# A change to a kernel

A Trainium2 kernel in raw Bass. Each change is traced through the code before it is run; then its result is given, and at the end why.

## The inputs

From the reference program:

~~~python
kernel_name = 'mk_vit_tower_d1_tok_img768_r4_e5d518'
~~~

The reference program's inputs, by name, type and shape:

~~~text
x: float32 [16, 2, 128, 128]
L0_tok_proj_w: float32 [192, 512]
L0_tok_proj_b: float32 [192]
L0_tok_pos_emb: float32 [1, 64, 192]
L0_attn_in_proj_w: float32 [768, 192]
L0_attn_conv_w: float32 [384, 1, 4]
L0_attn_conv_b: float32 [384]
L0_attn_x_proj_w: float32 [80, 384]
L0_attn_dt_proj_w: float32 [384, 48]
L0_attn_dt_proj_b: float32 [384]
L0_attn_A_log: float32 [384, 16]
L0_attn_D: float32 [384]
L0_attn_out_proj_w: float32 [192, 384]
L0_attn_alpha: float32 [384]
L0_attn_feature_gating: float32 [384]
L0_ffn_gate_w: float32 [8, 192]
L0_ffn_w1: float32 [8, 512, 192]
L0_ffn_w2: float32 [8, 192, 512]
L0_ffn_w3: float32 [8, 512, 192]
L0_ffn_ws1: float32 [512, 192]
L0_ffn_ws2: float32 [192, 512]
L0_ffn_ws3: float32 [512, 192]
~~~

## The kernel

This version passes the check below. Parts that the changes do not touch are left out, as marked.

~~~python
import numpy as np
import concourse.bass as bass
import concourse.mybir as mybir
from concourse.alu_op_type import AluOpType as ALU
from contextlib import ExitStack
F32 = mybir.dt.float32
F32R = mybir.dt.float32r
I32 = mybir.dt.int32
U32 = mybir.dt.uint32
ACT = mybir.ActivationFunctionType
AX = mybir.AxisListType
B, C_IN, IMG, PATCH = 16, 2, 128, 16
S = (IMG // PATCH) ** 2
D = 192
DA, DB = 128, D - 128
PD = C_IN * PATCH * PATCH
PK = PD // 128
T = B * S
TT = T // 128
G = 2
GT = T // G
GB = B // G
TPG = TT // G
I = 384
IC = I // 128
N = 16
R = 48
K = 4
NQ = 4
NB = N // NQ
PAIRS = TPG // 2
SLICES = NB * PAIRS
UNIT = 2 * NQ * 128
# ... lines 34 to 39 stand in the diff
SLOT_TILES = (2 * T + E * 127) // 128
TILES = TT + SLOT_TILES
ROW = 2 * DA + 4
FIRST_EXPERT, WEIGHT, TOKEN = 2 * DA, 2 * DA + 1, 2 * DA + 3
EPS = 1e-5
PARAMS = K + 1 + 1 + N + 1 + 1 + 1
P_CW, P_CB, P_DTB, P_A, P_D, P_ALPHA, P_FG = 0, K, K + 1, K + 2, K + 2 + N, K + 3 + N, K + 4 + N
def program(nc, xT_d, projT_d, projb_d, pos_d, inT_d, par_d, xpT_d, dtT_d, outT_d, gateT_d, w13T_d, w2T_d, out_d):
    ctx = ExitStack()
    with ctx:
# ... lines 50 to 55 left out
        STAGE = 3
        front_at = -(-nc.sbuf_base // 32) * 32
        sb("front_memory", [128, 3584])
        at = [front_at]
        def place(name, shape, dt=F32):
            size = -(-4 * int(np.prod(shape[1:])) // 32) * 32
            t = nc.alloc_sbuf_tensor_at(name, shape, dt, offset=at[0])
            at[0] += size
            return t
# ... lines 65 to 67 left out
        xpT = place("xpT", [128, IC, XP])
# ... lines 69 to 72 left out
        at[0] = front_at
        raw = place("raw", [128, STAGE, 2 * HID])
        W13 = 3 * 2 * HID
        LATE = 37376
# ... lines 77 to 93 stand in the diff
        xs_low = place("xs_low", [128, 2, 2, 128], F32R)
        ysb = place("ysb", [128, 2, D])
# ... lines 96 to 103 left out
        par = sb("par", [128, IC, PARAMS])
        negA = sb("negA", [128, IC, N])
        diagD = sb("diagD", [128, IC, 128])
        outT = sb("outT", [128, IC, D])
        gateTa = sb("gateTa", [DA, E])
        gateTb = sb("gateTb", [DB, E])
        ident = sb("ident", [128, 128])
        ones = sb("ones", [128, 128])
        before = sb("before", [128, 128])
# ... lines 113 to 116 left out
        h0 = sb("h0", [128, TT, D])
        xn = sb("xn", [128, TT, ROW])
        stats = sb("stats", [128, TT, 6])
        mv = sb("mv", [128, TT, 2])
        veps = sb("veps", [128, TT])
        rstd = sb("rstd", [128, TT])
        xnT = sb("xnT", [128, 2, T])
        ssm_at = -(-nc.sbuf_base // 32) * 32
        ssm = sb("ssm", [XP, G, GT])
        at[0] = ssm_at
        lg = place("lg", [128, TT, E])
# ... lines 128 to 146 left out
        sg = sb("sg", [128, G, IC, GT])
# ... lines 148 to 150 left out
        at[0] = sg_at
# ... lines 152 to 154 left out
        assert at[0] <= sg_at + 4 * G * IC * GT
# ... lines 156 to 162 stand in the diff
        ld_pos = sem("ld_pos")
# ... lines 164 to 169 left out
        low_ok = sem("low_ok")
        ident_ok = sem("ident_ok")
# ... lines 172 to 177 left out
        aggr_ok = sem("aggr_ok")
# ... lines 179 to 181 left out
        xn_tr = sem("xn_tr")
        xnT_ok = sem("xnT_ok")
        in_mm = sem("in_mm")
        pads_ok = sem("pads_ok")
        hidden_ok = sem("hidden_ok")
        conv_ok = sem("conv_ok")
        h_ok = sem("h_ok")
# ... lines 189 to 193 left out
        bt_ok = sem("bt_ok")
        diag_pool = sem("diag_pool")
        diag_act = sem("diag_act")
        uT_mm = sem("uT_mm")
        uT_ok = sem("uT_ok")
        dt_mm = sem("dt_mm")
        dt_lin = sem("dt_lin")
        lnp_ok = sem("lnp_ok")
        expA_ok = sem("expA_ok")
        negA_ok = sem("negA_ok")
        diag_ok = sem("diag_ok")
        dt_ok = sem("dt_ok")
        u_ok = sem("u_ok")
        starts_ok = sem("starts_ok")
        decay_ok = sem("decay_ok")
        dbu_mm = sem("dbu_mm")
        scan_ok = sem("scan_ok")
        cs_ok = sem("cs_ok")
        nsum_mm = sem("nsum_mm")
        yT_ok = sem("yT_ok")
        ysum_mm = sem("ysum_mm")
        yevac = sem("yevac")
        y_ok = sem("y_ok")
        op_mm = sem("op_mm")
        h1_ok = sem("h1_ok")
        zero_ok = sem("zero_ok")
        zero_st = sem("zero_st")
# ... lines 221 to 244 left out
        token_ok = sem("token_ok")
# ... lines 246 to 252 stand in the diff
        def of_unit(n):
            return n // (IC * SLICES), n // SLICES % IC, n % SLICES
        def unit_banks(n):
            return ps[:, 2 * (n % 2):2 * (n % 2) + 2, :]
# ... lines 257 to 269 stand in the diff
            act.wait_ge(raw_ld[v % STAGE], raw_count(v))
            act.activation(w13[:, e, 2 * half, :], raw[:, v % STAGE, :], ACT.Copy).then_inc(high_ok, 1)
        def raw_count(v):
            return 16 * sum(1 + HALVES[x][1] for x in range(v % STAGE, v + 1, STAGE))
        def low_part(eng, v):
            e, half = HALVES[v]
            eng.wait_ge(high_ok, v + 1)
            wait(eng, low_ok, v)
            rows = slice(DB * half, 128)
            eng.tensor_tensor(w13[rows, e, 1 + half, :], raw[rows, v % STAGE, :],
                              w13[rows, e, 2 * half, :].bitcast(F32), ALU.subtract).then_inc(low_ok, 1)
# ... lines 281 to 301 left out
        def _(sp):
# ... lines 303 to 306 left out
            def load_half(v):
                e, half = HALVES[v]
                wait(sp, low_ok, v - STAGE + 1)
                if half == 0:
                    sp.dma_start(raw[:, v % STAGE, :], w13T_d[e, 0:DA, :]).then_inc(raw_ld[v % STAGE], 16)
                else:
                    for rows in (slice(0, DB), slice(DB, 128)):
                        sp.dma_start(raw[rows, v % STAGE, :], w13T_d[e, DA:D, :]).then_inc(raw_ld[v % STAGE], 16)
# ... lines 315 to 332 left out
            sp.wait_ge(c_st[1], 16 * NB)
            for z in range(NB):
                load_c(1, z)
            sp.wait_ge(dt_mm, IC * G)
# ... lines 337 to 347 stand in the diff
                sp.dma_start(xs[:, r, :], rows_v[n][:, 0:2 * DA]).then_inc(xs_ld[r], 16)
# ... lines 349 to 366 stand in the diff
            load_rows(4, 0)
            with sp.Fori(0, (SLOT_TILES - 5) // 2) as j:
                for n in range(5, 7):
                    load_rows(j * 2 + n, n % 2)
            sp.wait_ge(sum_st, 16 * SLOT_TILES)
        def inverse_deviation(pool, chain, n):
            pool.wait_ge(aggr_ok, n + 1)
            sl = slice(TPG * (n % G), TPG * (n % G) + TPG)
            chain(pool.tensor_scalar(veps[:, sl], mv[:, sl, 1], EPS, 1.0, ALU.add, ALU.mult))
            pool.tensor_tensor(rstd[:, sl], veps[:, sl], neghalf[:, :], ALU.pow).then_inc(rstd_ok, 1)
# ... lines 377 to 384 left out
        def _(pool):
            link = [0]
            def chain(ins):
                link[0] += 1
                ins.then_inc(pool_c, 1)
                pool.wait_ge(pool_c, link[0])
# ... lines 391 to 400 left out
            pool.tensor_copy(xn[:, :, TOKEN], token_i[:, 0:TT]).then_inc(ids_ok, 1)
            chain(pool.memset(zeros[:, :, :], 0.0))
            pool.tensor_copy(zeros[:, :, TOKEN], token_i[:, TT:TT + 1].to_broadcast([128, 4])).then_inc(zero_ok, 1)
            pool.wait_ge(ident_ok, 2)
# ... lines 405 to 411 stand in the diff
                        diagB[:, s, q, :, :], ident[:, :].unsqueeze(1).to_broadcast([128, NQ, 128]),
                        bT[:, 0, 2 * a + q, NQ * z:NQ * (z + 1)].unsqueeze(2).to_broadcast([128, NQ, 128]), ALU.mult)
# ... lines 414 to 429 stand in the diff
            for t in range(TT):
                for k in range(2):
                    pool.indirect_dma_start(
                        out=rows_d, out_offset=bass.IndirectOffsetOnAxis(ap=pos_i[:, k, t:t + 1], axis=0),
                        in_=xn[:, t, :], in_offset=None).then_inc(scat_st, 16)
# ... lines 435 to 449 left out
                    add_result(bass.ds(j * 2 + n, 1), j * 2 + (n + TT), n % 2)
# ... lines 451 to 459 stand in the diff
        def _(act):
            link = [0]
            def chain(ins):
                link[0] += 1
                ins.then_inc(act_c, 1)
                act.wait_ge(act_c, link[0])
# ... lines 466 to 476 left out
            act.dma_start(gateTb[:, :], gateT_d[DA:D, :]).then_inc(ld_mid, 16)
            act.wait_ge(zero_ok, 1)
            for z in range(0, SLOT_TILES, 4):
                end = min(z + 4, SLOT_TILES)
                act.dma_start(rows_v[z:end].rearrange("s p d -> p s d"), zeros[:, 0:end - z, :]).then_inc(zero_st, 16)
# ... lines 482 to 488 stand in the diff
                if m < IC:
                    act.activation(hp[:, g, m, :, K - 1:],
                                   ps[:, PROJ_BANK[n], :].rearrange("p (b s) -> p b s", b=GB),
                                   ACT.Copy).then_inc(hidden_ok, 1)
                else:
                    act.activation(sg[:, g, m - IC, :], ps[:, PROJ_BANK[n], :],
                                   ACT.Copy if g else ACT.Silu).then_inc(hidden_ok, 1)
            def dt_linear(g, i):
                act.wait_ge(dt_mm, IC * g + i + 1)
                x = ps[:, FBANK if g else 1 + i, :]
                act.activation(dt[:, g, i, :], x, ACT.Identity, bias=par[:, i, P_DTB:P_DTB + 1])
# ... lines 500 to 511 stand in the diff
                z, a = s // PAIRS, s % PAIRS
                for q in range(2):
                    for n in range(NQ):
                        c = NQ * z + n
                        last = act.activation(diagB[:, s, q, n, :], ident[:, :], ACT.Copy,
                                              scale=bT[:, g, 2 * a + q, c:c + 1])
                last.then_inc(diag_act, 1)
            def decays_of(k):
                g, i, z = k // (IC * NB), k // NB % IC, k % NB
                act.wait_ge(dt_ok, IC * g + i + 1)
                if k >= DBUF:
                    act.wait_ge(scan_ok, PAIRS * (k - DBUF + 1))
                for n in range(NQ):
                    c = NQ * z + n
                    last = act.activation(
                        decays[:, k % DBUF, :, :, n, :].rearrange("p a q (b s) -> p (a q) b s", b=2)[:, :, :, 1:],
                        dt[:, g, i, :].rearrange("p (a b s) -> p a b s", a=TPG, b=2)[:, :, :, 1:], ACT.Exp,
                        scale=negA[:, i, c:c + 1])
                last.then_inc(decay_ok, 1)
            def y_transposed(z):
                act.wait_ge(nsum_mm, SLICES * (z + 1))
                if z >= 2:
                    act.wait_ge(ysum_mm, z - 1)
                act.activation(yT(z), summed_banks(z), ACT.Copy).then_inc(yT_ok, 1)
# ... lines 536 to 542 left out
            for i in range(IC):
                conv_silu(i)
                projected(IC + i)
# ... lines 546 to 570 stand in the diff
                    dt_linear(1, k - 6)
                if k == 8:
                    dt_softplus(1)
                if k == 11:
                    act.wait_ge(bt_ok, 2)
                if 11 <= k < 15:
# ... lines 577 to 599 stand in the diff
                    source = xnT[:, :, 128 * s:128 * (s + 1)]
# ... lines 601 to 603 left out
                act.activation(xs_high[:, r, :, :], source, ACT.Copy).then_inc(x_high_ok, 1)
            def silu(s, r):
                act.wait_ge(up_a, s + 1)
                wait(act, hm_ok, s - 1)
                act.activation(sa[:, r, :], ps[:, r, :], ACT.Silu).then_inc(sa_ok, 1)
            def h_copy(s, r):
                act.wait_ge(hm_tr, s + 1)
# ... lines 611 to 623 stand in the diff
        @block.vector
        def _(dve):
            link = [0]
            def chain(ins):
# ... lines 628 to 647 stand in the diff
                    dve.tensor_scalar(xn[:, t, 0:D], h0[:, t, :], mv[:, t, 0:1], rstd[:, t:t + 1],
                                      ALU.subtract, ALU.mult).then_inc(xn_ok, 1)
                if n >= G:
                    dve.wait_ge(xn_ok, TPG * (n + 1))
                    tiles = slice(TPG * (n % G), TPG * (n % G) + TPG)
                    dve.tensor_copy(xn[:, tiles, D:2 * DA], xn[:, tiles, DA:D]).then_inc(ends_ok, 1)
# ... lines 654 to 659 stand in the diff
            summed_rows(0, embedded, h0_ok)
            summed_rows(1, embedded, h0_ok, (0, 0))
# ... lines 662 to 669 left out
            def scan_coefficients(g):
                dve.wait_ge(xp_mm, g + 1)
                dve.tensor_copy(ssm[:, g, :], ps[0:XP, FBANK if g else 0, :]).then_inc(ssm_ok, 1)
            def b_columns(g):
                dve.wait_ge(bt_mm, g + 1)
                dve.tensor_copy(bT[:, g, :, :], ps[:, FBANK if g else 0, 0:TPG * N].rearrange("p (a n) -> p a n", a=TPG)
# ... lines 676 to 682 stand in the diff
                    ins = dve.scalar_tensor_tensor(out, hp[:, g, i, :, k:k + S], par[:, i, P_CW + k:P_CW + k + 1],
                                                   out, ALU.mult, ALU.add)
                    if k == K - 1:
# ... lines 686 to 716 stand in the diff
                if n >= SLOTS:
                    dve.wait_ge(nsum_mm, n - SLOTS + 1)
                dve.tensor_tensor_scan(
                    states[:, n % SLOTS, :], decays[:, n // PAIRS % DBUF, n % PAIRS, :, :, :].rearrange("p q n s -> p (q n s)"),
                    unit_banks(n).rearrange("p b n -> p (b n)"), 0.0, ALU.mult, ALU.add).then_inc(scan_ok, 1)
            def gated_sum(z):
                g, i = z // IC, z % IC
                dve.wait_ge(ysum_mm, z + 1)
                dve.wait_ge(hidden_ok, 4 * IC + 1 if g else 3 * IC)
                dve.tensor_tensor(sg[:, g, i, :], ps[:, YBANK, :], sg[:, g, i, :], ALU.mult).then_inc(yevac, 1)
# ... lines 727 to 757 stand in the diff
                dve.wait_ge(lexp_ok, 1)
                chain(dve.tensor_reduce(red[:, 1, :], sc[:, :, :], AX.X, ALU.add))
# ... lines 760 to 767 left out
            def one_hots():
# ... lines 769 to 780 left out
            def token_weights():
# ... lines 782 to 789 left out
            def tile_counts():
# ... lines 791 to 815 left out
            def slot_weights():
# ... lines 817 to 841 left out
            def result(s, r):
# ... lines 843 to 849 left out
                n = slice(s - TT, s - TT + 1) if isinstance(s, int) else bass.ds(s + -TT, 1)
# ... lines 851 to 859 stand in the diff
        @block.tensor
# ... lines 861 to 876 stand in the diff
            for t in range(TT):
                if t <= TPG:
# ... lines 879 to 889 left out
            def project(n):
                g, m = ORDER[n]
                if n in PROJ_FREE:
                    pe.wait_ge(hidden_ok, PROJ_FREE[n])
                pe.matmul(ps[:, PROJ_BANK[n], :], inTa[:, 128 * m:128 * (m + 1)], xnT[:, 0, GT * g:GT * (g + 1)],
                          start=True, stop=False)
                pe.matmul(ps[:, PROJ_BANK[n], :], inTb[:, 128 * m:128 * (m + 1)], xnT[0:DB, 1, GT * g:GT * (g + 1)],
# ... lines 897 to 906 stand in the diff
                pe.wait_ge(ssm_ok, g + 1)
                rows = slice(ROW_B, ROW_B + N)
                for q in range(TPG):
                    last = pe.transpose(ps[:, FBANK if g else 0, N * q:N * (q + 1)], ssm[rows, g, 128 * q:128 * (q + 1)],
                                        ident[rows, rows])
# ... lines 912 to 918 stand in the diff
                    pe.wait_ge(ssm_ok, 1)
                pe.matmul(ps[:, FBANK if g else 1 + i, :], dtT[:, 128 * i:128 * (i + 1)], ssm[0:R, g, :],
                          start=True, stop=True).then_inc(dt_mm, 1)
            def u_transposes(g, i):
# ... lines 923 to 932 stand in the diff
            pe.wait_ge(ld_par, 48)
# ... lines 934 to 941 left out
            coefficients(0)
# ... lines 943 to 952 stand in the diff
                    pe.wait_ge(bt_ok, 1)
# ... lines 954 to 956 left out
                if s == 0:
# ... lines 958 to 968 stand in the diff
                                     diagB[:, s, q, :, :].rearrange("p n t -> p (n t)"), start=True, stop=True)
                last.then_inc(dbu_mm, 1)
            def summed(n):
                z, s = n // SLICES, n % SLICES
                pe.wait_ge(cs_ok, n + 1)
                if s == 0:
# ... lines 975 to 981 stand in the diff
# ... lines 982 to 987 left out
            def skip_and_sum(z):
                g, i = z // IC, z % IC
                if z:
# ... lines 991 to 1015 stand in the diff
                    if n == 26:
                        pe.wait_ge(uT_ok, IC * G)
# ... lines 1018 to 1041 stand in the diff
            def x_transposes(s, r):
# ... lines 1043 to 1072 left out
                last.then_inc(hm_tr, 1)
# ... lines 1074 to 1094 stand in the diff
                    pe.matmul(o, ones[:, :], mcum[:, :, :].rearrange("p e t -> p (e t)"), start=True, stop=True)
# ... lines 1096 to 1140 left out
~~~

## The check

Each version is built for the chip and then run in the instruction-level simulator with its race detector on. The run must end, and the outputs must be finite and agree with the reference within bounds. A version can fail by a data race, a semaphore race, a deadlock, NaN or inf, wrong values, a read of memory that it has not written, or a refusal by the build. The simulator fills memory that was never written with NaN and refuses most reads of bytes that still belong to an earlier tile.

## Change 1, to the kernel above

~~~diff
--- before.py
+++ after.py
@@ -34,6 +34,7 @@
 UNITS = G * IC * SLICES
 ROW_B, ROW_C, XP = 64, 96, 112
 SLOTS, DBUF = 4, 3
+POOL_SLICES = 5
 E = 8
 HID = 512
 HC = HID // 128
@@ -77,17 +78,20 @@
         late_at = -(-nc.sbuf_base // 32) * 32
         sb("late_memory", [128, LATE])
         at[0] = late_at
-        dt = place("dt", [128, G, IC, GT])
-        uT = place("uT", [128, G, IC, GT])
+        steps_and_inputs = place("dt_uT", [128, G, 2, IC, GT])
+        dt, uT = (steps_and_inputs[:, :, n, :, :] for n in range(2))
         diagB = place("diagB", [128, SLICES, 2, NQ, 128])
         decays = place("decays", [128, DBUF, 2, 2, NQ, 128])
-        h = place("h", [128, G, IC, GT])
         states = place("states", [128, SLOTS, UNIT])
+        u = place("u", [128, IC, GT])
+        hid1 = place("hidden1", [128, IC, GT])
+        w13_end = at[0]
+        hid = [place("hidden0", [128, IC, GT]), hid1]
         c_all = place("c_all", [128, SLICES, UNIT])
-        u = place("u", [128, IC, GT])
         assert at[0] <= late_at + 4 * LATE
         at[0] = late_at
         w13 = place("w13", [128, E + 1, 3, 2 * HID], F32R)
+        assert at[0] == w13_end
         w2 = place("w2", [128, E + 1, HC * D])
         xs = place("xs", [128, 2, 2 * DA])
         xs_high = place("xs_high", [128, 2, 2, 128], F32R)
@@ -156,7 +160,7 @@
         xT = c_all[:, :, :].rearrange("p s n -> p (s n)")[:, 0:PK * T].rearrange("p (k t) -> p k t", k=PK)
         hp = states[:, :, :].rearrange("p r n -> p (r n)")[:, 0:G * IC * GB * (S + K - 1)].rearrange(
             "p (g i b s) -> p g i b s", g=G, i=IC, b=GB)
-        zeros = uT[:, :, :, :].rearrange("p g i n -> p (g i n)")[:, 0:4 * ROW].rearrange("p (s d) -> p s d", s=4)
+        zeros = uT[:, 1, :, :].rearrange("p i n -> p (i n)")[:, 0:4 * ROW].rearrange("p (s d) -> p s d", s=4)
         ps = ctx.enter_context(nc.psum_tensor("ps", [128, 8, 512], F32))
         ld_x = [sem(f"ld_x{n}") for n in range(TPG + 1)]
         ld_proj = sem("ld_proj")
@@ -246,7 +250,8 @@
         add_start = sem("add_start")
         spare_st = sem("spare_st")
         sum_st = sem("sum_st")
-        OBANK = (0, 7)
+        def with_output_bank(t):
+            return ps[:, YBANK if t > TPG and t % 2 else FBANK, 0:D]
         ORDER = [(0, 0), (0, 1), (0, 2), (1, 0), (1, 1), (1, 2), (0, 3), (0, 4), (0, 5), (1, 3), (1, 4), (1, 5)]
         PROJ_BANK = [4, 5, 6, 7, 4, 5, 5, 6, 7, 7, 7, 7]
         YBANK, FBANK = 6, 7
@@ -257,13 +262,13 @@
         def summed_banks(z):
             return ps[:, 4 + z % 2, :]
         def yT(z):
-            return xnT[:, z % 2, 0:GT]
+            return xnT[:, z % 2, GT * (z // IC):GT * (z // IC + 1)]
         rows_v = rows_d.rearrange("(s p) d -> s p d", p=128)
         sum_v = out_d.rearrange("(s p) d -> s p d", p=128)
         HALVES = [(e, half) for e in range(E + 1) for half in range(2)]
-        IN_DT, BEFORE_DOWN, BEFORE_SCATTER = 2, 6, 8
+        IN_DT, BEFORE_SCATTER = 2, 10
         def late_halves(s):
-            first = BEFORE_SCATTER + 2 * (s - 2)
+            first = BEFORE_SCATTER + 2 * (s - 3)
             return range(max(first, BEFORE_SCATTER), min(first + 2, len(HALVES)))
         def high_part(act, v):
             e, half = HALVES[v]
@@ -337,11 +342,18 @@
             sp.wait_ge(in_mm, 4 * IC)
             for v in range(STAGE):
                 load_half(v)
-            sp.wait_ge(cs_ok, UNITS)
-            for e in range(E + 1):
+            def load_w2(e):
                 sp.dma_start(w2[:, e, :].rearrange("p (c d) -> p c d", c=HC),
                              w2T_d[e].rearrange("(c p) d -> p c d", p=128)).then_inc(ld_w2 if e else ld_w2s, 16)
-            for v in range(STAGE, BEFORE_SCATTER + STAGE):
+            sp.wait_ge(ysum_mm, IC)
+            for e in range(2):
+                load_w2(e)
+            for v in range(STAGE, IN_DT + STAGE):
+                load_half(v)
+            sp.wait_ge(cs_ok, UNITS)
+            for e in range(2, E + 1):
+                load_w2(e)
+            for v in range(IN_DT + STAGE, IN_DT + STAGE + 3):
                 load_half(v)
             def load_rows(n, r):
                 wait(sp, xs_tr, n - 1)
@@ -349,18 +361,16 @@
             def store_shared(n):
                 sp.wait_ge(ysb_ok, n + 1)
                 sp.dma_start(sum_v[n], ysb[:, n % 2, :]).then_inc(y_st[n % 2], 16)
-            EARLY = TT // 2 + 1
+            EARLY = TT - 1
             for n in range(EARLY):
-                for v in late_halves(n + 1):
-                    if v + STAGE < len(HALVES):
-                        load_half(v + STAGE)
+                first = IN_DT + STAGE + 3 + 2 * n
+                for v in range(first, min(first + 2, len(HALVES))):
+                    load_half(v)
                 store_shared(n)
             sp.wait_ge(scat_st, 16 * 2 * TT)
             for n in range(2):
                 load_rows(n, n)
             sp.dma_start(info[:, :, :], rows_v[:, :, 2 * DA:].rearrange("s p d -> p s d")).then_inc(info_ld, 16)
-            for n in range(EARLY, TT - 1):
-                store_shared(n)
             for n in range(2, 4):
                 load_rows(n, n % 2)
             store_shared(TT - 1)
@@ -405,7 +415,7 @@
             for g in range(G):
                 inverse_deviation(pool, chain, g)
             pool.wait_ge(bt_ok, 1)
-            for s in range(SLICES // 2):
+            for s in range(POOL_SLICES):
                 z, a = s // PAIRS, s % PAIRS
                 for q in range(2):
                     ins = pool.tensor_tensor(
@@ -414,16 +424,22 @@
                 ins.then_inc(diag_pool, 1)
             for n in range(UNITS):
                 weighted(pool, n)
-                if n == 17:
-                    for i in range(IC):
-                        pool.wait_ge(dt_ok, IC + i + 1)
-                        pool.tensor_tensor(u[:, i, :], dt[:, 1, i, :], h[:, 1, i, :], ALU.mult).then_inc(u_ok, 1)
-            for v in range(BEFORE_DOWN):
+                if n in (17, 18, 19):
+                    i = n - 17
+                    pool.wait_ge(dt_ok, IC + i + 1)
+                    pool.tensor_tensor(u[:, i, :], dt[:, 1, i, :], hid[1][:, i, :], ALU.mult).then_inc(u_ok, 1)
+                if n in (36, 38):
+                    pool.wait_ge(cs_ok, n + 1)
+                    low_part(pool, (n - 36) // 2)
+                    pool.wait_ge(low_ok, (n - 34) // 2)
+                if n == 42:
+                    inverse_deviation(pool, chain, G)
+            pool.wait_ge(cs_ok, UNITS)
+            for v in range(IN_DT, IN_DT + 2):
                 low_part(pool, v)
-            pool.wait_ge(low_ok, BEFORE_DOWN)
-            for g in range(G):
-                inverse_deviation(pool, chain, G + g)
-            for v in range(BEFORE_DOWN, BEFORE_SCATTER):
+            pool.wait_ge(low_ok, IN_DT + 2)
+            inverse_deviation(pool, chain, G + 1)
+            for v in range(IN_DT + 2, BEFORE_SCATTER):
                 low_part(pool, v)
             pool.wait_ge(low_ok, BEFORE_SCATTER)
             pool.wait_ge(pos_ok, 1)
@@ -451,9 +467,9 @@
         def transposed_to_sbuf(act, n):
             g = n % G
             act.wait_ge(xn_tr, n + 1)
-            bank, end = (2, DB) if n < G else (4, 128)
-            act.activation(xnT[:, 0, g * GT:(g + 1) * GT], ps[:, bank, :], ACT.Copy).then_inc(xnT_ok, 1)
-            act.activation(xnT[0:end, 1, g * GT:(g + 1) * GT], ps[0:end, bank + 1, :], ACT.Copy).then_inc(xnT_ok, 1)
+            banks, end = ((2, 3), DB) if n < G else ((FBANK, 4), 128)
+            act.activation(xnT[:, 0, g * GT:(g + 1) * GT], ps[:, banks[0], :], ACT.Copy).then_inc(xnT_ok, 1)
+            act.activation(xnT[0:end, 1, g * GT:(g + 1) * GT], ps[0:end, banks[1], :], ACT.Copy).then_inc(xnT_ok, 1)
             if n >= G:
                 act.wait_ge(xnT_ok, 2 * (n + 1))
         @block.scalar
@@ -482,7 +498,7 @@
             act.dma_start(sum_v[TT], zeros[:, 0, 0:D]).then_inc(spare_st, 16)
             def conv_silu(i):
                 act.wait_ge(conv_ok, i + 1)
-                act.activation(h[:, 0, i, :], h[:, 0, i, :], ACT.Silu).then_inc(h_ok, 1)
+                act.activation(hid[0][:, i, :], hid[0][:, i, :], ACT.Silu).then_inc(h_ok, 1)
             def projected(n):
                 g, m = ORDER[n]
                 act.wait_ge(in_mm, n + 1)
@@ -500,12 +516,13 @@
                 act.activation(u[:, i, :], x, ACT.Abs, bias=par[:, i, P_DTB:P_DTB + 1]).then_inc(dt_lin, 1)
             def dt_softplus(g):
                 act.wait_ge(dt_lin, IC * (g + 1))
+                act.preload_act_table_set("natural_log_exp_and_others")
                 chain(act.activation(u[:, :, :], u[:, :, :], ACT.Exp, scale=-1.0))
                 for i in range(IC):
                     act.activation(u[:, i, :], u[:, i, :], ACT.Ln, bias=1.0).then_inc(lnp_ok, 1)
             def u_transposed(g, i):
                 act.wait_ge(uT_mm, IC * g + i + 1)
-                act.activation(uT[:, g, i, :], ps[:, FBANK if g else 4, :], ACT.Copy).then_inc(uT_ok, 1)
+                act.activation(uT[:, g, i, :], ps[:, FBANK if g or i else 4, :], ACT.Copy).then_inc(uT_ok, 1)
             def diagonals(g, s):
                 if g:
                     act.wait_ge(dbu_mm, 2 * SLICES + s + 1)
@@ -546,25 +563,26 @@
             for i in range(IC):
                 dt_linear(0, i)
             dt_softplus(0)
-            act.wait_ge(zero_st, 16 * -(-SLOT_TILES // 4))
-            act.wait_ge(spare_st, 16)
+            act.wait_ge(bt_ok, 1)
+            diagonals(0, 5)
             act.wait_ge(negA_ok, 1)
             act.wait_ge(starts_ok, 1)
             u_transposed(0, 0)
             decays_of(0)
-            act.wait_ge(bt_ok, 1)
-            for k in range(1, G * IC * NB):
+            decays_of(1)
+            diagonals(0, 6)
+            decays_of(2)
+            diagonals(0, 7)
+            decays_of(3)
+            act.wait_ge(conv_ok, IC * G)
+            act.activation(hid[1][:, :, :], hid[1][:, :, :], ACT.Silu).then_inc(h_ok, IC)
+            for n in range(2 * IC, 3 * IC):
+                projected(n)
+            u_transposed(0, 1)
+            for k in range(4, G * IC * NB):
                 decays_of(k)
-                if k == 1:
-                    u_transposed(0, 1)
+                if k == 5:
                     u_transposed(0, 2)
-                if k == 2:
-                    for s in range(SLICES // 2, SLICES):
-                        diagonals(0, s)
-                    act.wait_ge(conv_ok, IC * G)
-                    act.activation(h[:, 1, :, :], h[:, 1, :, :], ACT.Silu).then_inc(h_ok, IC)
-                    for n in range(2 * IC, 3 * IC):
-                        projected(n)
                 if 6 <= k < 6 + IC:
                     if k == 6:
                         act.wait_ge(uT_mm, IC)
@@ -577,23 +595,23 @@
                     for s in range(PAIRS * (k - 11), PAIRS * (k - 10)):
                         diagonals(1, s)
                 if k == 12:
+                    act.wait_ge(zero_st, 16 * -(-SLOT_TILES // 4))
+                    act.wait_ge(spare_st, 16)
                     for i in range(IC):
                         u_transposed(1, i)
                 if 15 <= k < 15 + IC:
                     projected(3 * IC + k - 15)
+                if k == 17:
+                    act.wait_ge(dbu_mm, IC * SLICES)
+                    for v in range(IN_DT):
+                        high_part(act, v)
                 if k == 18:
                     act.wait_ge(hidden_ok, 4 * IC)
                     act.activation(sg[:, 1, :, :], sg[:, 1, :, :], ACT.Silu).then_inc(hidden_ok, 1)
                 if k % NB == NB - 1 and k >= 2 * NB - 1:
                     y_transposed(k // NB - 1)
-            act.wait_ge(decay_ok, G * IC * NB)
-            for v in range(IN_DT):
-                high_part(act, v)
-            act.wait_ge(dbu_mm, UNITS)
-            y_transposed(G * IC - 1)
-            for v in range(IN_DT, BEFORE_DOWN):
-                high_part(act, v)
             transposed_to_sbuf(act, G)
+            act.wait_ge(cs_ok, UNITS - 1)
             def x_high(s, r):
                 wait(act, up_c, s - 1)
                 if isinstance(s, int) and s < TT:
@@ -611,13 +629,21 @@
                 act.activation(hT[:, r, :, :], ps[:, 5, :].rearrange("p (c n) -> p c n", c=HC),
                                ACT.Copy).then_inc(hT_ok, 1)
             def between(s):
-                if s == -1:
-                    for v in range(BEFORE_DOWN, BEFORE_SCATTER):
+                if s == 0:
+                    act.wait_ge(dbu_mm, UNITS)
+                    y_transposed(G * IC - 1)
+                    act.wait_ge(ysum_mm, G * IC)
+                    for v in range(IN_DT, IN_DT + 2):
                         high_part(act, v)
+                if s == 1:
                     transposed_to_sbuf(act, G + 1)
-                if s == 0:
+                    for v in range(IN_DT + 2, IN_DT + 5):
+                        high_part(act, v)
+                if s == 2:
                     act.wait_ge(lmax_ok, 1)
                     act.activation(sc[:, :, :], lg[:, :, :], ACT.Exp).then_inc(lexp_ok, 1)
+                    for v in range(IN_DT + 5, BEFORE_SCATTER):
+                        high_part(act, v)
                 for v in late_halves(s):
                     high_part(act, v)
             stage_loop(act, [(1, silu), (2, x_high), (0, h_copy)], between)
@@ -628,20 +654,25 @@
                 link[0] += 1
                 ins.then_inc(dve_c, 1)
                 dve.wait_ge(dve_c, link[0])
+            def statistics(t, added):
+                dve.wait_ge(added, t + 1)
+                dve.bn_stats(stats[:, t, :], h0[:, t, :])
+            def moments(g, added):
+                tiles = range(TPG * g, TPG * (g + 1))
+                dve.wait_ge(added, TPG * (g + 1))
+                chain(dve.bn_stats(stats[:, tiles[-1], :], h0[:, tiles[-1], :]))
+                for t in tiles:
+                    last = dve.bn_aggr(mv[:, t, :], stats[:, t, :])
+                last.then_inc(aggr_ok, 1)
             def summed_rows(g, add, added, last_norm=None):
                 tiles = range(TPG * g, TPG * (g + 1))
                 for t in tiles:
                     add(t)
                     if t > tiles[0]:
-                        dve.wait_ge(added, t)
-                        dve.bn_stats(stats[:, t - 1, :], h0[:, t - 1, :])
+                        statistics(t - 1, added)
                     if last_norm and t == tiles[last_norm[1]]:
                         normed(last_norm[0])
-                dve.wait_ge(added, TPG * (g + 1))
-                chain(dve.bn_stats(stats[:, t, :], h0[:, t, :]))
-                for t in tiles:
-                    last = dve.bn_aggr(mv[:, t, :], stats[:, t, :])
-                last.then_inc(aggr_ok, 1)
+                moments(g, added)
             def normed(n):
                 dve.wait_ge(rstd_ok, n + 1)
                 for t in range(TPG * (n % G), TPG * (n % G) + TPG):
@@ -654,6 +685,7 @@
             dve.memset(hp[:, :, :, :, 0:K - 1].rearrange("p g i b s -> p (g i b) s"), 0.0).then_inc(pads_ok, 1)
             dve.wait_ge(ld_pos, 48)
             chain(dve.tensor_tensor(posb[:, :], posb[:, :], projb[:, :], ALU.add))
+            dve.memset(decays[:, :, :, :, :, 0::S].rearrange("p r a q n b -> p (r a q n) b"), 0.0).then_inc(starts_ok, 1)
             def embedded(t):
                 dve.wait_ge(patch_mm, t + 1)
                 dve.tensor_tensor(h0[:, t, :], ps[:, t % 2, 0:D], posb[:, :], ALU.add).then_inc(h0_ok, 1)
@@ -676,7 +708,7 @@
                                 ).then_inc(bt_ok, 1)
             def convolved(g, i):
                 dve.wait_ge(hidden_ok, IC * g + i + 1)
-                out = h[:, g, i, :].rearrange("p (b s) -> p b s", b=GB)
+                out = hid[g][:, i, :].rearrange("p (b s) -> p b s", b=GB)
                 chain(dve.tensor_scalar(out, hp[:, g, i, :, 0:S], par[:, i, P_CW:P_CW + 1],
                                         par[:, i, P_CB:P_CB + 1], ALU.mult, ALU.add))
                 for k in range(1, K):
@@ -686,31 +718,27 @@
                         ins.then_inc(conv_ok, 1)
                     else:
                         chain(ins)
+            dve.wait_ge(ident_ok, 2)
+            for i in range(IC):
+                dve.tensor_scalar(diagD[:, i, :], ident[:, :], par[:, i, P_D:P_D + 1], None,
+                                  ALU.mult).then_inc(diag_ok, 1)
+            dve.wait_ge(expA_ok, 1)
+            dve.tensor_scalar(negA[:, :, :], negA[:, :, :], -1.0, None, ALU.mult).then_inc(negA_ok, 1)
             for i in range(IC):
                 convolved(0, i)
             convolved(1, 0)
             scan_coefficients(0)
             b_columns(0)
-            for i in range(1, IC):
-                convolved(1, i)
-            dve.wait_ge(ident_ok, 2)
-            dve.wait_ge(conv_ok, IC * G)
-            dve.memset(decays[:, :, :, :, :, 0::S].rearrange("p r a q n b -> p (r a q n) b"), 0.0).then_inc(starts_ok, 1)
-            for i in range(IC):
-                dve.tensor_scalar(diagD[:, i, :], ident[:, :], par[:, i, P_D:P_D + 1], None,
-                                  ALU.mult).then_inc(diag_ok, 1)
-            dve.wait_ge(expA_ok, 1)
-            dve.tensor_scalar(negA[:, :, :], negA[:, :, :], -1.0, None, ALU.mult).then_inc(negA_ok, 1)
-            def time_steps(g):
-                for i in range(IC):
-                    dve.wait_ge(lnp_ok, IC * g + i + 1)
-                    chain(dve.scalar_tensor_tensor(dt[:, g, i, :], dt[:, g, i, :], 0.0, u[:, i, :],
-                                                   ALU.max, ALU.add))
-                    end = dt[:, g, i, S - 1::S]
-                    dve.tensor_scalar(end, end, par[:, i, P_ALPHA:P_ALPHA + 1], None, ALU.mult).then_inc(dt_ok, 1)
-                    if g == 0:
-                        dve.wait_ge(dt_ok, i + 1)
-                        dve.tensor_tensor(u[:, i, :], dt[:, 0, i, :], h[:, 0, i, :], ALU.mult).then_inc(u_ok, 1)
+            convolved(1, 1)
+            def time_step(g, i):
+                dve.wait_ge(lnp_ok, IC * g + i + 1)
+                chain(dve.scalar_tensor_tensor(dt[:, g, i, :], dt[:, g, i, :], 0.0, u[:, i, :],
+                                               ALU.max, ALU.add))
+                end = dt[:, g, i, S - 1::S]
+                dve.tensor_scalar(end, end, par[:, i, P_ALPHA:P_ALPHA + 1], None, ALU.mult).then_inc(dt_ok, 1)
+                if g == 0:
+                    dve.wait_ge(dt_ok, i + 1)
+                    dve.tensor_tensor(u[:, i, :], dt[:, 0, i, :], hid[0][:, i, :], ALU.mult).then_inc(u_ok, 1)
             def scanned(n):
                 dve.wait_ge(decay_ok, n // PAIRS + 1)
                 dve.wait_ge(dbu_mm, n + 1)
@@ -727,31 +755,41 @@
                 dve.wait_ge(yevac, z + 1)
                 end = sg[:, g, i, S - 1::S]
                 dve.tensor_scalar(end, end, par[:, i, P_FG:P_FG + 1], None, ALU.mult).then_inc(y_ok, 1)
-            time_steps(0)
+            def with_output(t):
+                dve.wait_ge(op_mm, t + 1)
+                dve.tensor_tensor(h0[:, t, :], with_output_bank(t), h0[:, t, :], ALU.add).then_inc(h1_ok, 1)
+            time_step(0, 0)
             for n in range(UNITS):
                 scanned(n)
-                if n == 6:
+                if n == 1:
+                    convolved(1, 2)
+                    dve.wait_ge(conv_ok, IC * G)
+                if n in (3, 5):
+                    time_step(0, (n - 1) // 2)
+                if n == 7:
                     scan_coefficients(1)
                 if n == 8:
                     b_columns(1)
-                if n == 16:
-                    time_steps(1)
+                if n in (16, 17, 18):
+                    time_step(1, n - 16)
                 if n % SLICES == SLICES - 2 and n >= SLICES:
                     gated_sum(n // SLICES - 1)
-            gated_sum(G * IC - 1)
-            dve.wait_ge(xn_tr, G)
-            def with_output(t):
-                dve.wait_ge(op_mm, t + 1)
-                dve.tensor_tensor(h0[:, t, :], ps[:, OBANK[t % 2], 0:D], h0[:, t, :], ALU.add).then_inc(h1_ok, 1)
-            summed_rows(0, with_output, h1_ok)
-            summed_rows(1, with_output, h1_ok, (G, 1))
+                if n in (34, 36, 38, 40):
+                    with_output((n - 34) // 2)
+                if n in (35, 37, 39):
+                    statistics((n - 35) // 2, h1_ok)
+                if n == 41:
+                    moments(0, h1_ok)
+                if n == 45:
+                    normed(G)
             def over_e(ap):
                 return ap.unsqueeze(2).to_broadcast([128, TT, E])
             def second_rows():
-                normed(G + 1)
+                gated_sum(G * IC - 1)
+                summed_rows(1, with_output, h1_ok)
             def shifted_logits():
                 dve.wait_ge(lg_mm, G)
-                chain(dve.tensor_copy(lg[:, :, :], ps[:, 7, 0:TT * E].rearrange("p (t e) -> p t e", t=TT)))
+                chain(dve.tensor_copy(lg[:, :, :], ps[:, 4, 0:TT * E].rearrange("p (t e) -> p t e", t=TT)))
                 chain(dve.tensor_reduce(red[:, 0, :], lg[:, :, :], AX.X, ALU.max))
                 dve.tensor_tensor(lg[:, :, :], lg[:, :, :], over_e(red[:, 0, :]), ALU.subtract).then_inc(lmax_ok, 1)
             def top_two():
@@ -851,9 +889,11 @@
                 dve.tensor_tensor(ysb[:, r, :], ps[:, 6 + r, 0:D], weight[:, n].to_broadcast([128, D]),
                                   ALU.mult).then_inc(ysb_ok, 1)
             def between(s):
-                for stage in {-1: (second_rows,), 0: (shifted_logits, top_two), 1: (one_hots, token_weights),
-                              2: (tile_counts, slots), 3: (tile_experts,), TT + 1: (slot_weights,)}.get(s, ()):
+                for stage in {0: (second_rows,), 2: (shifted_logits, top_two), 3: (one_hots, token_weights),
+                              4: (tile_counts, slots), 5: (tile_experts,), TT + 1: (slot_weights,)}.get(s, ()):
                     stage()
+                if s == 1:
+                    normed(G + 1)
                 for v in late_halves(s):
                     low_part(dve, v)
             stage_loop(dve, [(1, gated), (2, x_low), (-1, result)], between)
@@ -861,16 +901,19 @@
         def _(pe):
             def transposes(n):
                 g = n % G
-                if n:
-                    pe.wait_ge(xnT_ok, 2 * n)
-                bank, end = (2, DB) if n < G else (4, 128)
+                if n < G:
+                    banks, end = (2, 3), DB
+                else:
+                    banks, end = (FBANK, 4), 128
+                if n == 1:
+                    pe.wait_ge(xnT_ok, 2)
                 for q in range(TPG):
                     pe.wait_ge(xn_ok, TPG * n + q + 1)
-                    pe.transpose(ps[:, bank, 128 * q:128 * (q + 1)], xn[:, TPG * g + q, 0:DA], ident[:, :])
+                    pe.transpose(ps[:, banks[0], 128 * q:128 * (q + 1)], xn[:, TPG * g + q, 0:DA], ident[:, :])
                 if n >= G:
                     pe.wait_ge(ends_ok, n - G + 1)
                 for q in range(TPG):
-                    last = pe.transpose(ps[0:end, bank + 1, 128 * q:128 * (q + 1)], xn[:, TPG * g + q, DA:DA + end],
+                    last = pe.transpose(ps[0:end, banks[1], 128 * q:128 * (q + 1)], xn[:, TPG * g + q, DA:DA + end],
                                         ident[:, :])
                 last.then_inc(xn_tr, 1)
             pe.wait_ge(ld_proj, 16)
@@ -897,10 +940,10 @@
                           start=False, stop=True).then_inc(in_mm, 1)
             def coefficients(g):
                 if g:
-                    pe.wait_ge(hidden_ok, 3 * IC)
+                    pe.wait_ge(uT_ok, 2)
                 for i in range(IC):
                     pe.wait_ge(h_ok, IC * g + i + 1)
-                    last = pe.matmul(ps[0:XP, FBANK if g else 0, :], xpT[:, i, :], h[:, g, i, :],
+                    last = pe.matmul(ps[0:XP, FBANK if g else 0, :], xpT[:, i, :], hid[g][:, i, :],
                                      start=(i == 0), stop=(i == IC - 1))
                 last.then_inc(xp_mm, 1)
             def b_transposes(g):
@@ -912,7 +955,7 @@
                 last.then_inc(bt_mm, 1)
             def time_step_product(g, i):
                 if g:
-                    pe.wait_ge(bt_ok, 2)
+                    pe.wait_ge(uT_ok, IC)
                     if i:
                         pe.wait_ge(dt_lin, IC * g + i)
                 else:
@@ -923,10 +966,14 @@
                 pe.wait_ge(u_ok, IC * g + i + 1)
                 if g:
                     pe.wait_ge(dt_lin, IC * G)
+                elif i == 1:
+                    pe.wait_ge(hidden_ok, 3 * IC)
+                elif i == 2:
+                    pe.wait_ge(bt_ok, 2)
                 if i:
                     pe.wait_ge(uT_ok, IC * g + i)
                 for q in range(TPG):
-                    last = pe.transpose(ps[:, FBANK if g else 4, 128 * q:128 * (q + 1)], u[:, i, 128 * q:128 * (q + 1)],
+                    last = pe.transpose(ps[:, FBANK if g or i else 4, 128 * q:128 * (q + 1)], u[:, i, 128 * q:128 * (q + 1)],
                                         ident[:, :])
                 last.then_inc(uT_mm, 1)
             pe.wait_ge(xnT_ok, 2)
@@ -943,10 +990,11 @@
             for i in range(IC):
                 time_step_product(0, i)
             b_transposes(0)
-            for n in range(2 * IC, 3 * IC):
+            for n in range(2 * IC, 3 * IC - 1):
                 project(n)
             pe.wait_ge(diag_ok, IC)
             u_transposes(0, 0)
+            project(3 * IC - 1)
             def inputs(n):
                 g, i, s = of_unit(n)
                 if n == 0:
@@ -958,11 +1006,11 @@
                     pe.wait_ge(uT_ok, IC * g + i + 1)
                 if i == 0:
                     if g:
-                        pe.wait_ge(diag_act, SLICES // 2 + s + 1)
-                    elif s < SLICES // 2:
+                        pe.wait_ge(diag_act, SLICES - POOL_SLICES + s + 1)
+                    elif s < POOL_SLICES:
                         pe.wait_ge(diag_pool, s + 1)
                     else:
-                        pe.wait_ge(diag_act, s - SLICES // 2 + 1)
+                        pe.wait_ge(diag_act, s - POOL_SLICES + 1)
                 for q in range(2):
                     t = 2 * (s % PAIRS) + q
                     last = pe.matmul(unit_banks(n)[:, q, :], uT[:, g, i, 128 * t:128 * (t + 1)],
@@ -975,7 +1023,7 @@
                     if z >= 2:
                         pe.wait_ge(yT_ok, z - 1)
                     else:
-                        pe.wait_ge(uT_ok, IC) if z == 0 else pe.wait_ge(hidden_ok, 2 * IC + 1)
+                        pe.wait_ge(uT_ok, 1) if z == 0 else pe.wait_ge(hidden_ok, 2 * IC + 1)
                 for q in range(2):
                     t = 2 * (s % PAIRS) + q
                     for c in range(NQ):
@@ -991,25 +1039,38 @@
                     pe.wait_ge(yevac, z)
                 else:
                     pe.wait_ge(hidden_ok, 2 * IC + 2)
-                pe.matmul(ps[:, YBANK, :], diagD[:, i, :], h[:, g, i, :], start=True, stop=True)
+                pe.matmul(ps[:, YBANK, :], diagD[:, i, :], hid[g][:, i, :], start=True, stop=True)
                 pe.wait_ge(yT_ok, z + 1)
                 for q in range(TPG):
                     last = pe.matmul(ps[:, YBANK, 128 * q:128 * (q + 1)], yT(z)[:, 128 * q:128 * (q + 1)], ident[:, :],
                                      start=False, stop=True, is_transpose=True, skip_group_check=True)
                 last.then_inc(ysum_mm, 1)
+            def output(t):
+                g, q = t // TPG, t % TPG
+                if q == 0:
+                    pe.wait_ge(y_ok, IC * (g + 1))
+                    pe.wait_ge(xnT_ok, 2 * (G + 1)) if g else pe.wait_ge(hidden_ok, 4 * IC)
+                if g == 0 and t or g and q >= 2:
+                    pe.wait_ge(h1_ok, t - g)
+                for i in range(IC):
+                    last = pe.matmul(with_output_bank(t), sg[:, g, i, 128 * q:128 * (q + 1)], outT[:, i, :],
+                                     start=(i == 0), stop=(i == IC - 1))
+                last.then_inc(op_mm, 1)
             LAG = SLOTS - 1
             for n in range(UNITS):
                 inputs(n)
-                if n in (1, 2):
-                    u_transposes(0, n)
+                if n in (34, 36, 38, 40):
+                    output((n - 34) // 2)
                 if n >= LAG:
                     summed(n - LAG)
-                if n == 6:
+                if n in (6, 10):
+                    u_transposes(0, (n - 2) // 4)
+                if n == 7:
                     coefficients(1)
-                if n == 8:
+                if n == 9:
                     b_transposes(1)
-                if n in (9, 11, 13):
-                    time_step_product(1, (n - 9) // 2)
+                if n in (10, 12, 14):
+                    time_step_product(1, (n - 10) // 2)
                 if n in (20, 21, 22):
                     u_transposes(1, n - 20)
                 if n in (26, 28, 30):
@@ -1018,24 +1079,13 @@
                     project(3 * IC + (n - 26) // 2)
                 if n >= SLICES + LAG and n % SLICES == LAG + 1:
                     skip_and_sum(n // SLICES - 1)
-            for n in range(UNITS - LAG, UNITS):
+            transposes(G)
+            for n in range(UNITS - LAG, UNITS - 1):
                 summed(n)
-            skip_and_sum(G * IC - 1)
-            for t in range(TT):
-                g, q = t // TPG, t % TPG
-                if q == 0:
-                    pe.wait_ge(y_ok, IC * (g + 1))
-                if t >= 2:
-                    pe.wait_ge(h1_ok, t - 1)
-                for i in range(IC):
-                    last = pe.matmul(ps[:, OBANK[t % 2], 0:D], sg[:, g, i, 128 * q:128 * (q + 1)], outT[:, i, :],
-                                     start=(i == 0), stop=(i == IC - 1))
-                last.then_inc(op_mm, 1)
-            pe.wait_ge(h1_ok, TT)
             def logits(g):
-                pe.wait_ge(xnT_ok, 2 * (G + g + 1))
+                pe.wait_ge(xnT_ok, 2 * (G + G))
                 for t in range(TPG * g, TPG * (g + 1)):
-                    o = ps[:, 7, t * E:(t + 1) * E]
+                    o = ps[:, 4, t * E:(t + 1) * E]
                     pe.matmul(o, xnT[:, 0, 128 * t:128 * (t + 1)], gateTa[:, :], start=True, stop=False)
                     last = pe.matmul(o, xnT[0:DB, 1, 128 * t:128 * (t + 1)], gateTb[:, :], start=False, stop=True)
                 last.then_inc(lg_mm, 1)
@@ -1074,21 +1124,30 @@
             def down(s, r):
                 we = expert(w2, s)
                 pe.wait_ge(hT_ok, s + 1)
+                if isinstance(s, int) and s == 0:
+                    pe.wait_ge(h1_ok, TT)
+                if isinstance(s, int) and s == 1:
+                    pe.wait_ge(xnT_ok, 2 * (G + 2))
                 wait(pe, ysb_ok, s - 1)
                 for c in range(HC):
                     last = pe.matmul(ps[:, 6 + r, 0:D], hT[:, r, c, :], we[:, c * D:(c + 1) * D],
                                      start=(c == 0), stop=(c == HC - 1))
                 last.then_inc(down_mm, 1)
             def between(s):
-                if s == -2:
-                    transposes(G)
-                    logits(0)
-                    transposes(G + 1)
+                if s == -1:
                     pe.wait_ge(ld_w2s, 16)
                     pe.wait_ge(low_ok, 2)
                 if s == 0:
+                    summed(UNITS - 1)
+                    skip_and_sum(G * IC - 1)
+                    for t in range(TPG, TT):
+                        output(t)
+                if s == 1:
+                    transposes(G + 1)
+                if s == 2:
+                    logits(0)
                     logits(1)
-                if s == 2:
+                if s == 4:
                     pe.wait_ge(mcum_ok, 1)
                     pe.wait_ge(consts_ok, 3)
                     o = ps[:, 4, 0:E * (TT + 1)]
~~~

### Trace

1. Inventory, in diff order.
- `POOL_SLICES = 5`: Pool builds diagonals 0..4.
- The late region is laid out again: `dt`/`uT` interleaved by g, `hid[0]` under `w2`, `c_all` last. `zeros` moves to `uT[:,1]`.
- Output banks become `with_output_bank` (6/7). `yT` takes the g half of `xnT`.
- `BEFORE_SCATTER` = 10, and `late_halves` starts at s=3.
- SP: `load_w2` is split, `load_half` regrouped, and `EARLY = TT - 1`; the loop `range(EARLY, TT - 1)` is removed.
- Pool: `u` products at 17..19, `low_part` at 36/38, `inverse_deviation` moved.
- ACT: transposes use banks 7/4, a table preload is added, diagonals, silu and decays are reordered, and high parts move into `between`.
- DVE: start memset and diagonals earlier, `time_step`, `with_output` inside the scan, `between` shifted by one or two.
- PE: `u_transposes`, `coefficients`, `output`, `transposes(G)`, logits in bank 4, waits in `down`.

2. Late layout, in words per partition. dt_uT 6144, diagB 8192 (to 14336), decays 6144 (to 20480), states 4096 (to 24576), u 1536, hid1 1536 (to 27648). w13 is 9·3·1024 = 27648, so `assert at[0] == w13_end` holds. hidden0 ends at 29184 and c_all at 37376 = LATE. It fits exactly.

3. Does `load_w2(0..1)` overwrite live data? w2 slices 0 and 1 take 1536 words from 27648, exactly hidden0. The last reader is the `diagD` matmul of z=2, and `sp.wait_ge(ysum_mm, IC)` follows it. Slices 2..8 cover c_all, after `cs_ok` ≥ 48. Closed.

4. Are the `w13` high parts safe? v=0,1 land in words 0..3072, dt/uT of g=0. `act.wait_ge(dbu_mm, IC * SLICES)` = 24 covers the uT reads, and the g=0 decays are covered by `act.wait_ge(scan_ok, PAIRS * (k - DBUF + 1))` = 30 in decays_of(17), ahead of it on ACT. Closed.

5. `zeros`: 4·ROW = 4·260 = 1040 words within the 1536 of uT g=1. The zero_st and spare_st waits at k=12 stand just before `u_transposed(1, i)`. Closed.

6. `transposes(G)` in banks 7 and 4: bank 4 held z=4's sum. `skip_and_sum(4)` at n=44 waited for `yT_ok` 5, so ACT has read it. Bank 7's last user is `output(2)`; the `xn_ok` wait follows normed(G), which follows moments(0). `output(3)` uses bank 6 only if t > TPG, so t=3 and t=4 also use bank 7, and h1_ok reaches 4 before moments. `yT(5)` writes xnT columns 512.., apart from the columns that transposed_to_sbuf(G) writes. Closed.

7. `output(0)` at n=34 needs `y_ok` 3, which comes from gated_sum(2) on DVE at scan n=30. skip_and_sum(2) is at PE n=28. DVE's with_output(0) follows scan 34, whose input is issued before output(0). No cycle.

8. Half loading. SP's `load_half(v)` waits for low_ok v-2. v=3,4 need 1 and 2 (Pool at 36 and 38, high parts at ACT k=17). v=5,6,7 need 3,4,5, from high parts v=2,3 in between(0) and v=4 in between(1), whose raw data (v≤4) is loaded. At n=0, halves 8 and 9 need low_ok 6 and 7; at n=1, 10 and 11 need 8 and 9; at n=4, 16 and 17 need 14 and 15, given by DVE at s=4 and 5. This part advances.

9. Now the stores against the first row loads. With TT = 8, EARLY = 7, SP executes `store_shared(0)`..`store_shared(6)` before `load_rows(0, 0)`. `store_shared(6)` has `sp.wait_ge(ysb_ok, n + 1)` = 7, the completion of result(6). Before the change EARLY was 5, so only ysb_ok 5 was needed.

10. Who needs load_rows(0)? Tile 8 is the first slot tile. `x_high` takes its source from xnT only for `isinstance(s, int) and s < TT`; tile 8 takes it from `xs`, loaded by SP. ACT runs `stage_loop(act, [(1, silu), (2, x_high), (0, h_copy)], between)`. Iteration 6 is silu(7), x_high(8), h_copy(6) in the listed order. The stage_loop body and the xs branch of x_high are left out, but the offsets agree with the starts at s=-2 and with `slot_weights` at TT+1, just where result(8) has offset -1.

11. Could result(6) come without x_high(8)? `result(6)` needs down(6), which has `pe.wait_ge(hT_ok, s + 1)` = 7, given by h_copy(6). That stands behind x_high(8) on ACT; the Trainium skill's PSUM page gives ScalarE and VectorE as strict FIFO. On DVE, `[(1, gated), (2, x_low), (-1, result)]` gives iteration 6 as gated(7), x_low(8), result(5). x_low(8) needs x_high(8), so even result(5) is behind it. At that point ysb_ok can be at most 5.

12. The cycle: SP at store_shared(5) waits for ysb_ok 6. DVE's result(5) is behind x_low(8). x_low(8) waits for ACT's x_high(8), and x_high(8) waits for load_rows(0), which stands behind store_shared(5) and store_shared(6) on SP. The old count of 5 needs only result(4), in DVE iteration 5, so it had no such cycle. The retained order agrees: load_rows(2) serves tile 10 at iteration 8, may follow result(6) of iteration 7, and store_shared(7) is placed after it.

13. Could the scatter release it? `scat_st` comes from Pool after slots at s=4, but the load itself is issued only by SP. No other line loads `xs`. The cycle stays.

14. Remaining places. `between` on PE at s=0 does summed(47) into bank 5; the banks of `x_transposes` are in left-out lines, so nothing is settled there. ACT's `cs_ok` wait of 47 leaves only c_all slice 7 (words 36352..37376) live, while xs_high ends at 35584. Closed.

15. Weighing. The layout and the early overlaps close on printed lines. The store count before the first row load makes a wait cycle on every schedule, given the listed stage order. The unresolved bank question rests on unseen lines. The forecast is a hang while the tiles pass from shared to routed work.

Verdict before the run: it deadlocks (chance of passing: 14 in 100).

### Result

The version deadlocked.

~~~text
DeadlockException: Deadlock detected!
simulate(): machine quiescent with 8 timeline(s) still parked — deadlock:
  Core 0: DVE waits for ACT, ACT waits for PE, PE waits for SP, SP waits for DVE.
  The program has branches, so an instruction said to be still to come may never run.
  Core 0: DVE is stuck at I-1698 (TensorTensor, kernel.py:874): x_high_ok (Sem182) is 8 and must be >= 9. ACT I-1014 (Activation, kernel.py:622) would add 1, but ACT is stuck at it; 8 more instructions would add to it.
  Core 0: ACT is stuck at I-1014 (Activation, kernel.py:622): xs_tr (Sem181) is 0 and must be >= 1. PE I-2922 (Matmult, kernel.py:1098) would add 1, but comes 2 instructions after I-2920, where PE is stuck; 8 more instructions would add to it.
  Core 0: PE is stuck at I-2920 (EventSemaphore, just before kernel.py:1097): xs_ld0 (Sem179) is 0 and must be >= 16. SP I-201 (DMACopy, kernel.py:360) would add 16, but comes 2 instructions after I-197, where SP is stuck; 3 more instructions would add to it.
  Core 0: SP is stuck at I-197 (DMACopy, kernel.py:363): ysb_ok (Sem191) is 5 and must be >= 6. DVE I-1701 (TensorTensor, kernel.py:884) would add 1, but comes 2 instructions after I-1698, where DVE is stuck; 11 more instructions would add to it.
  Core 0: PL is stuck at I-484 (EventSemaphore, just before kernel.py:452): slots_ok (Sem195) is 0 and must be >= 1. DVE I-1726 (TensorTensor, kernel.py:864) would add 1, but comes 18 instructions after I-1698, where DVE is stuck.
~~~

## Trying a fix

Step 12 found it: SP's I-197 is store_shared(5), wanting ysb_ok 6 at 5; behind it stands the load PE needs for xs_ld0. A repair must issue both first row loads after TT - 3 = 5 stores, the remaining two stores following.

~~~diff
--- before.py
+++ after.py
@@ -362,5 +362,5 @@
                 sp.wait_ge(ysb_ok, n + 1)
                 sp.dma_start(sum_v[n], ysb[:, n % 2, :]).then_inc(y_st[n % 2], 16)
-            EARLY = TT - 1
+            EARLY = TT - 3
             for n in range(EARLY):
                 first = IN_DT + STAGE + 3 + 2 * n
@@ -372,4 +372,6 @@
                 load_rows(n, n)
             sp.dma_start(info[:, :, :], rows_v[:, :, 2 * DA:].rearrange("s p d -> p s d")).then_inc(info_ld, 16)
+            for n in range(EARLY, TT - 1):
+                store_shared(n)
             for n in range(2, 4):
                 load_rows(n, n % 2)
~~~

Five stores need only ysb_ok 5, which the stalled run had reached; Pool stood past its scatter, so scat_st can complete. The half loads still finish: 8 + 2·4 gives halves 16 and 17 at n = 4. Stores 5 and 6 come once each, before store 7. The remaining risk is a fault in the routed tiles that the stall hid, but their printed order is then the one that passed before. Chance of passing: 88 in 100.

The patched version passed the check.

The pass confirms that stopping at five stores before the row loads breaks the cycle; the patched version was not run on a chip. The patch cures the fault and gives up only the stores of tiles 5 and 6 ahead of those loads.

The cause's "must issue both first row loads after TT - 3 = 5 stores" is too strict: five is the most, and only `load_rows(0, 0)` has to precede store 5. The two hunks were not tested apart.

## Why change 1 failed

The deciding rule is in the code: each queue issues in order, so the first slot-tile load must not stand behind a store that needs result(5). The kernel before the change was protected by `EARLY = TT // 2 + 1`, which is 5, and by the loop `for n in range(EARLY, TT - 1):` after the loads.

On a chip, not run, the same waits could not be met; the Trainium skill's page on debugging hangs lists unsatisfiable semaphore waits as a cause.

The trace in hindsight. The forecast of a deadlock was right, and steps 9 to 12 decided it. They leave out PE: the message shows ACT waiting on `xs_tr` and PE on `xs_ld0`, between `load_rows(0, 0)` and x_high(8).

Step 6 is false at "Bank 7's last user is `output(2)`", and its own later sentence on t=3 contradicts it. `output(3)` is issued at n=40, before `transposes(G)`, and t=3 is not above TPG=4, so it uses bank 7. The `xn_ok` wait covers it too.

Steps 10 and 11 rested on the left-out `stage_loop` body; the message confirms it on DVE, where the instruction that would next add to `ysb_ok` comes after the one stuck on `x_high_ok`. It does not show where h_copy(6) stands on ACT, and the cycle does not need that. Step 14 left bank 5 open; the patched version keeps those lines and passed the simulator, which does not settle the chip.

To carry over. When a change moves a wait ahead of another instruction on one in-order queue, as here the waits of output stores ahead of an input load, check that the wait can be met without any instruction that now stands behind it.
